# A change to a kernel

A Trainium2 kernel in raw Bass. Each change is traced through the code before it is run; then its result is given, and at the end why.

## The inputs

The reference program's inputs, by name, type and shape:

~~~text
x: float32 [8, 256, 512]
ctx_2048: float32 [8, 256, 512]
L0_attn_Wq: float32 [16, 512, 32]
L0_attn_bq: float32 [16, 32]
L0_attn_Wk: float32 [16, 512, 32]
L0_attn_bk: float32 [16, 32]
L0_attn_Wv: float32 [16, 512, 32]
L0_attn_bv: float32 [16, 32]
L0_attn_Wo: float32 [512, 512]
L0_attn_bo: float32 [512]
L0_xattn_ssm_kernel: float32 [32, 512]
L0_xattn_D: float32 [32]
L0_ffn_router_weight: float32 [8, 512]
L0_ffn_gate_up_proj: float32 [8, 704, 512]
L0_ffn_down_proj: float32 [8, 512, 352]
L0_ffn_sh_gate_w: float32 [1408, 512]
L0_ffn_sh_up_w: float32 [1408, 512]
L0_ffn_sh_down_w: float32 [512, 1408]
L0_ffn_shared_gate_w: float32 [1, 512]
L1_attn_Wq: float32 [512, 512]
L1_attn_bq: float32 [512]
L1_attn_Wk: float32 [512, 128]
L1_attn_bk: float32 [128]
L1_attn_Wv: float32 [512, 128]
L1_attn_bv: float32 [128]
L1_attn_Wo: float32 [512, 512]
L1_attn_bo: float32 [512]
L1_xattn_Wq: float32 [512, 512]
L1_xattn_bq: float32 [512]
L1_xattn_Wk: float32 [512, 512]
L1_xattn_bk: float32 [512]
L1_xattn_Wv: float32 [512, 512]
L1_xattn_bv: float32 [512]
L1_xattn_Wo: float32 [512, 512]
L1_xattn_bo: float32 [512]
L1_ffn_w_gate: float32 [2048, 512]
L1_ffn_w_up: float32 [2048, 512]
L1_ffn_w_down: float32 [512, 2048]
~~~

## The kernel

This version passes the check below. Parts that the changes do not touch are left out, as marked.

~~~python
from contextlib import ExitStack
import numpy as np
import concourse.bass as bass
from concourse import mybir
from concourse.alu_op_type import AluOpType as ALU
F32 = mybir.dt.float32
F32R = mybir.dt.float32r
BF16 = mybir.dt.bfloat16
I32 = mybir.dt.int32
F8 = mybir.dt.float8e4
ACT = mybir.ActivationFunctionType
AX_X = mybir.AxisListType.X
# ... lines 13 to 29 left out
        self.eng, self.sem, self.it, self.n, self.k = eng, sem, it, per_iteration, 0
# ... lines 31 to 34 left out
    def after(self, k=None):
# ... lines 36 to 50 left out
    def sem(self, name):
        self.sems.append(self.nc.alloc_semaphore(name=f"{self.tag}_{name}"))
        return self.sems[-1]
# ... lines 54 to 79 left out
            nc.gpsimd.tensor_copy(c.ident16[:, :], c.ident[:, :]).then_inc(c.filled, 1)
def wait(eng, sem, count):
    if not isinstance(count, int) or count > 0:
        eng.wait_ge(sem, count)
def attention(nc, c, tag, kind, x_in, x_out, w, zero_x=None, zero_y=None):
    gqa, cross = kind == "gqa", kind == "cross"
    causal = not cross
    scale = 1.0 if gqa else DH ** -0.5
    out_scale = D ** -0.5 if gqa else 1.0
    KV = 4 * DH if gqa else D
    J = DH // 2
    with ExitStack() as ctx:
        room = Room(nc, ctx, tag)
        sb, sem = room.sb, room.sem
        names = ["wq", "wkv", "wo"] if gqa else ["wv", "wq", "wk", "wo"]
        width = {"wq": D, "wk": D, "wv": D, "wkv": 2 * KV, "wo": D}
        W = {n: (sb(n + "_hi", [P, KC, width[n]], F32R), sb(n + "_lo", [P, KC, width[n]], F32R)) for n in names}
        stage = sb("stage", [P, 2, KC, D], F32)
        bo_row = sb("bo_row", [P, D], F32)
        if gqa:
            bq_row = sb("bq_row", [P, D], F32)
            bkv_row = sb("bkv_row", [P, 2 * KV], F32)
            cos = sb("cos", [P, NT, J], F32)
            sin = sb("sin", [P, NT, J], F32)
        else:
            bq_col = sb("bq_col", [P, KC], F32)
            bk_col = sb("bk_col", [P, KC], F32)
            bv_row = sb("bv_row", [P, D], F32)
        x_sb = sb("x_sb", [P, NT, D], F32)
        xr_sb = sb("xr_sb", [P, NT, D], F32)
        xT = (sb("xT_hi", [P, KC, T], F32R), sb("xT_lo", [P, KC, T], F32R))
        if cross:
            c_sb = sb("c_sb", [P, KC, T], F32)
            cT = (sb("cT_hi", [P, KC, T], F32R), sb("cT_lo", [P, KC, T], F32R))
        else:
            cT = xT
        qT = sb("qT", [P, KC, T], BF16 if gqa else F32)
        kT = sb("kT", [P, NG, T], BF16 if gqa else F32)
        if gqa:
            q_sb = sb("q_sb", [P, NT, D], F32)
            qc_sb = sb("qc_sb", [P, NT, D], F32)
            qs_sb = sb("qs_sb", [P, NT, D], F32)
            q16 = sb("q16", [P, NT, D], BF16)
            k_sb = sb("k_sb", [P, NT, KV], F32)
            kc_sb = sb("kc_sb", [P, NT, KV], F32)
            ks_sb = sb("ks_sb", [P, NT, KV], F32)
            k16 = sb("k16", [P, NT, NG, HG, DH], BF16)
        v_new = sb("v_new", [P, NT, KV], F32)
        v_sb = sb("v_sb", [P, NT, KV], F32)
        v_last = sb("v_last", [P, NT, KV // NG], F32)
        p_sb = sb("p_sb", [P, 2, HG, NT, T], F32)
        pT_sb = sb("pT_sb", [P, 2, HG, 512], F32)
        nmax = sb("nmax", [P, HG, NT], F32)
        rowsum = sb("rowsum", [P, HG, NT], F32)
        rsum = sb("rsum", [P, 2, HG, NT], F32)
        oT = (sb("oT_hi", [P, KC, T], F32R), sb("oT_lo", [P, KC, T], F32R))
        r_sb = sb("r_sb", [P, NT, D], F32)
        stats = sb("stats", [P, NT, 6], F32)
        mv = sb("mv", [P, NT, 2], F32)
        veps = sb("veps", [P, NT], F32)
        rstd = sb("rstd", [P, NT], F32)
        shift = sb("shift", [P, NT], F32)
        y_sb = sb("y_sb", [P, NT, D], F32)
        s_ps = room.ps("s_ps", [P, HG, 512], F32)
        job_ps = room.ps("job_ps", [P, 2, 512], F32)
        ring_ps = room.ps("ring_ps", [P, 2, 512], F32)
        w_in = [sem(f"w_in{n}") for n in range(len(names))]
        w_hi, w_lo = sem("w_hi"), sem("w_lo")
        small_in = sem("small_in")
        x_loaded, xr_loaded, xr_ready, xr_used = sem("x_loaded"), sem("xr_loaded"), sem("xr_ready"), sem("xr_used")
        c_loaded, c_hi, c_lo = sem("c_loaded"), sem("c_hi"), sem("c_lo")
        job_full = sem("job_full")
        job_hi = sem("job_hi")
        job_done, job_copied = sem("job_done"), sem("job_copied")
        scaled, crossed, rotated = [[sem(f"{n}_{part}") for part in ("q0", "q1", "k0", "k1")] for n in ("scaled", "crossed", "rotated")]
        v_ready, v_last_ready = sem("v_ready"), sem("v_last_ready")
        s_full, max_ready, exp_ready = sem("s_full"), sem("max_ready"), sem("exp_ready")
        normed, o_hi = sem("normed"), sem("o_hi")
        ring_full, dve_emptied, act_emptied = sem("ring_full"), sem("dve_emptied"), sem("act_emptied")
        stats_ready, var_ready, rstd_ready = sem("stats_ready"), sem("var_ready"), sem("rstd_ready")
        y_ready, y_stored = sem("y_ready"), sem("y_stored")
        inverted, mean_ready, shift_ready = sem("inverted"), sem("mean_ready"), sem("shift_ready")
        spare = sem("spare")
        zero = zero_x is not None
        if zero:
            zeros = sb("zeros", [P, 4, D], F32)
            zeros_ready, zeroed = sem("zeros_ready"), sem("zeroed")
            rows_x = zero_x.rearrange("(b m p q) d -> b m p q d", b=B, p=P, q=4)
            rows_y = zero_y[2 * TOKENS:2 * TOKENS + B * 2 * P, :].rearrange("(b p q) d -> b p q d", b=B, q=2)
            assert rows_x.shape[1] == 2 and 2 * TOKENS + B * 2 * P >= UNITS * ROWS
        PAIRS = [slice(0, 2), slice(2, 4)]
        keys = [P if causal and tt == 0 else T for tt in range(NT)]
        place = [0, keys[0]]
        if gqa:
            JOBS = [([("Q", 0)], [("Q", 1)]),
                    ([("Y", 0)], [("Y", 1)]),
                    ([("KV", 0)], [("KV", 1), ("N", 0)]),
                    ([("TQ", 0)], [("TK", 0), ("N", 1)])]
            FIRST = [("X", 0), ("X", 1), ("Q", 0), ("Q", 1), ("KV", 0), ("KV", 1), ("TQ", 0), ("TK", 0), ("N", 0), ("N", 1)]
        else:
            JOBS = [([("QK", 0)], [("V", 0)]),
                    ([("Y", 0)], [("Y", 1)]),
                    ([("QK", 1)], [("QK", 2)]),
                    ([("V", 1)], [("QK", 3), ("N", 0), ("N", 1)])]
            FIRST = [("X", 0), ("X", 1), ("V", 0), ("V", 1), ("QK", 0), ("QK", 1), ("QK", 2), ("QK", 3), ("N", 0), ("N", 1)]
        STEADY = [j for step in JOBS for slot in step for j in slot]
        LAST_V = ("KV", 1) if gqa else ("V", 1)
        def copied_of(jobs):
            return sum(what in ("TQ", "TK") for what, i in jobs)
        class Round:
            def __init__(self, b, units=True, has_next=True, has_prev=True, has_x=True):
                self.b, self.units, self.has_next, self.has_prev = b, units, has_next, has_prev
                self.has_x = has_next and has_x
                has = {"Y": has_prev, "N": self.has_x}
                self.jobs = [j for j in (STEADY if units or not has_next else FIRST) if has.get(j[0], has_next)]
                early = len(FIRST) + len(STEADY) - 2
                if not units and has_next:
                    self.base = 0
                elif not has_prev:
                    self.base = len(FIRST)
                elif has_next:
                    self.base = early + (b - 1) * len(STEADY)
                else:
                    self.base = early + (B - 2) * len(STEADY) - 2 + (0 if units else 2)
                c = copied_of(FIRST)
                self.copied = ((b + 1) * c if units or has_next else B * c) if c else 0
                if not units and has_next:
                    self.done_base = 0
                elif not has_prev:
                    self.done_base = len(FIRST) - c
                elif has_next:
                    self.done_base = early - 2 * c + (b - 1) * (len(STEADY) - c)
                else:
                    self.done_base = early - 2 * c + (B - 2) * (len(STEADY) - c) - 2 + (0 if units else 2)
            def count(self, job):
                return self.base + self.jobs.index(job) + 1
            def wait_done(self, eng, n):
                n = max(n, 0)
                by_act = copied_of(self.jobs[:n])
                wait(eng, job_done, self.done_base + n - by_act)
                if gqa:
                    wait(eng, job_copied, self.copied + by_act)
            def done(self, job):
                n = self.jobs.index(job) + 1
                return self.done_base + n - copied_of(self.jobs[:n])
            def done_before(self, job):
                if isinstance(self.b, int) and self.b <= 1:
                    before = FIRST if self.b == 0 else Round(0, has_prev=False).jobs
                elif not self.has_next:
                    before = Round(2, has_x=False).jobs
                else:
                    before = STEADY
                n = before.index(job) + 1
                return self.done_base + (n - copied_of(before[:n]) - (len(before) - copied_of(before)))
            def count_x(self, job):
                return (self.b + (2 if job[0] == "N" else 1)) * NT + job[1] + 1
            def bank(self, job):
                if self.units:
                    return job_ps[:, self.jobs.index(job) % 2, :], 1
                return s_ps[:, self.jobs.index(job) % 4, :], 3
        def rounds(eng, run):
            run(Round(-1, units=False, has_prev=False))
            run(Round(0, has_prev=False))
            run(Round(1))
# ... lines 244 to 281 left out
        def _(sp):
# ... lines 283 to 287 left out
            def run(r):
                if not r.units and r.has_next:
                    load(0)
                    for n, name in enumerate(names):
                        if n >= 2:
                            sp.wait_ge(w_lo, n - 1)
                        sp.dma_start(stage[:, n % 2, :, 0:width[name]],
                                     w[name].rearrange("(k p) n -> p k n", p=P)).then_inc(w_in[n], 16)
                        if n == 0:
                            sp.dma_start(bo_row[:, :], row_of(w["bo"], D)).then_inc(small_in, 16)
                            if gqa:
                                sp.dma_start(bq_row[:, :], row_of(w["bq"], D)).then_inc(small_in, 16)
                                sp.dma_start(bkv_row[:, :], row_of(w["bkv"], 2 * KV)).then_inc(small_in, 16)
                                sp.dma_start(cos[:, :, :], w["cos"].rearrange("(t p) j -> p t j", p=P)).then_inc(small_in, 16)
                                sp.dma_start(sin[:, :, :], w["sin"].rearrange("(t p) j -> p t j", p=P)).then_inc(small_in, 16)
                            else:
                                sp.dma_start(bq_col[:, :], w["bq"].rearrange("(k p) -> p k", p=P),
                                             allow_slow_non_contiguous=True).then_inc(small_in, 16)
                                sp.dma_start(bk_col[:, :], w["bk"].rearrange("(k p) -> p k", p=P),
                                             allow_slow_non_contiguous=True).then_inc(small_in, 16)
                                sp.dma_start(bv_row[:, :], row_of(w["bv"], D)).then_inc(small_in, 16)
                if r.has_x:
                    sp.wait_ge(job_full, r.base if r.units else r.count(("X", 1)))
                    load(r.b + 2)
                if r.units:
                    wait(sp, xr_used, r.b)
                    sp.dma_start(xr_sb[:, :, :], batch_of(x_rows, r.b)).then_inc(xr_loaded, 16)
                    if zero:
                        if isinstance(r.b, int) and r.b == 0:
                            sp.wait_ge(zeros_ready, 1)
                        for m in range(2):
                            sp.dma_start(rows_x[bass.ds(r.b, 1), m].rearrange("o p q d -> (o p) q d"), zeros[:, :, :]).then_inc(zeroed, 16)
                        sp.dma_start(rows_y[bass.ds(r.b, 1)].rearrange("o p q d -> (o p) q d"), zeros[:, 0:2, :]).then_inc(zeroed, 16)
                if r.has_prev:
                    sp.wait_ge(y_ready, r.b)
                    sp.dma_start(batch_of(y_rows, r.b - 1), y_sb[:, :, :]).then_inc(y_stored, 16)
            rounds(sp, run)
            sp.wait_ge(y_stored, 16 * B)
            if zero:
                sp.wait_ge(zeroed, 48 * B)
        @block.gpsimd
        def _(pool):
            if zero:
                nc.gpsimd.memset(zeros[:, :, :], 0.0).then_inc(zeros_ready, 1)
            pool.wait_ge(small_in, 80 if gqa else 64)
            VG = KV // NG
            def run(r):
                b = r.b
                def normalise(g, p, b):
                    pool.wait_ge(inverted, (b * NG + g) * 2 + p + 1)
                    pool.sem_inc(spare, 1)
                    for h in range(HG)[PAIRS[p]]:
                        for tt in range(NT):
                            x = p_sb[:, g % 2, h, tt, 0:keys[tt]]
                            last = nc.gpsimd.tensor_scalar(x, x, rsum[:, g % 2, h, tt:tt + 1], out_scale, ALU.mult, ALU.mult)
                    last.then_inc(normed, 1)
                def context_lo(b):
                    pool.wait_ge(c_hi, b + 1)
                    nc.gpsimd.tensor_tensor(cT[1][:, :, :], c_sb[:, :, :], cT[0][:, :, :].bitcast(F32),
                                            ALU.subtract).then_inc(c_lo, 1)
                def times_sin(part):
                    t = part % NT
                    src, dst, heads = (q_sb, qs_sb, H) if part < NT else (k_sb, ks_sb, NG)
                    pool.wait_ge(job_done, r.done(("Q" if part < NT else "KV", t)))
                    x = src[:, t, :].rearrange("p (h r j) -> p h r j", r=2, j=J)
                    s = dst[:, t, :].rearrange("p (h r j) -> p h r j", r=2, j=J)
                    sn = sin[:, t:t + 1, :].to_broadcast([P, heads, J])
                    nc.gpsimd.tensor_tensor(s[:, :, 0, :], x[:, :, 1, :], sn, ALU.mult)
                    nc.gpsimd.tensor_tensor(s[:, :, 1, :], x[:, :, 0, :], sn, ALU.mult).then_inc(crossed[part], 1)
                def take_values():
                    pool.wait_ge(job_done, r.done_before(LAST_V))
                    if r.has_prev:
                        pool.wait_ge(ring_full, ring_at("out", NG - 2, 0, b - 1)[0] + 1)
                    wait(pool, v_last_ready, b)
                    pool.sem_inc(spare, 1)
                    nc.gpsimd.tensor_copy(v_sb[:, :, 0:KV - VG], v_new[:, :, 0:KV - VG]).then_inc(v_ready, 1)
                    nc.gpsimd.tensor_copy(v_last[:, :, :], v_new[:, :, KV - VG:KV]).then_inc(v_ready, 1)
                def take_last_values():
                    if r.has_prev:
                        pool.wait_ge(ring_full, ring_at("out", NG - 1, 0, b - 1)[0] + 1)
                    pool.wait_ge(v_ready, 2 * b + 2)
                    pool.sem_inc(spare, 1)
                    nc.gpsimd.tensor_copy(v_sb[:, :, KV - VG:KV], v_last[:, :, :]).then_inc(v_last_ready, 1)
                def root():
                    pool.wait_ge(var_ready, b)
                    nc.gpsimd.tensor_tensor(rstd[:, :], veps[:, :], c.half[:, 0:NT], ALU.pow).then_inc(rstd_ready, 1)
                def residual():
                    pool.wait_ge(xr_loaded, 16 * b + 16)
                    for t in range(NT):
                        nc.gpsimd.tensor_tensor(xr_sb[:, t, :], xr_sb[:, t, :], bo_row[:, :], ALU.add).then_inc(xr_ready, 1)
                if not r.units:
                    if r.has_next:
                        if cross:
                            context_lo(0)
                        if gqa:
                            for part in range(4):
                                times_sin(part)
                        if cross:
                            context_lo(1)
                    if r.has_prev:
                        normalise(NG - 1, 1, b - 1)
                        root()
                    return
                for g in range(NG):
                    if g:
                        normalise(g - 1, 1, b)
                    elif r.has_prev:
                        normalise(NG - 1, 1, b - 1)
                    if g == 0:
                        take_values()
                    if g == 1:
# ... lines 399 to 410 stand in the diff
                            times_sin(0)
                        if g == 2:
                            times_sin(3)
                if cross and r.has_x:
                    context_lo(b + 2)
            rounds(pool, run)
        @block.tensor
        def _(pe):
            def run(r):
                b = r.b
                def transposed(out, t, src):
                    for k in range(KC):
                        last = nc.tensor.transpose(out[:, k * P:(k + 1) * P], src[:, t, k * P:(k + 1) * P], c.ident[:, :])
                    return last
                def project_t(out, name, srcT, j):
                    for k in range(KC):
                        last = mm3(nc, out, [a[:, k, j * P:(j + 1) * P] for a in W[name]],
                                   [a[:, k, :] for a in srcT], k == 0, k == KC - 1)
                    return last
                def project(out, name, srcT, t):
                    for k in range(KC):
                        last = mm3(nc, out, [a[:, k, t * P:(t + 1) * P] for a in srcT],
                                   [a[:, k, :] for a in W[name]], k == 0, k == KC - 1)
                    return last
                def turn16(out, src):
                    out = out.bitcast(BF16).rearrange("p (k t) -> p k t", t=T)
                    for t in range(NT):
                        for k in range(KC):
                            last = nc.tensor.transpose(out[:, k, t * P:(t + 1) * P], src[:, t, k * P:(k + 1) * P],
                                                       c.ident16[:, :])
                    return last
                def weights(name):
                    if not r.units:
                        pe.wait_ge(w_lo, names.index(name) + 1)
                def do(job):
                    if job not in r.jobs:
                        return
                    what, i = job
                    out, held = r.bank(job)
                    r.wait_done(pe, r.jobs.index(job) - held)
                    if what in ("V", "QK", "Q", "KV"):
                        if r.units:
                            r.wait_done(pe, 0)
                        else:
                            pe.wait_ge(job_done, r.done(("X", i if what == "V" else 1)))
                    if what in ("X", "N"):
                        if i == 0:
                            pe.wait_ge(x_loaded, (r.count_x(job) - 1) // NT * 16 + 16 if not r.units else b * 16 + 48)
                        last = transposed(out, i, x_sb)
                    elif what == "V":
                        weights("wv")
                        if cross and i == 0:
                            pe.wait_ge(c_lo, b + 2)
                        last = project(out, "wv", cT, i)
                    elif what == "Q":
                        weights("wq")
                        last = project(out, "wq", xT, i)
                    elif what == "KV":
                        weights("wkv")
                        last = project(out[:, 0:2 * KV], "wkv", xT, i)
                    elif what == "Y":
                        weights("wo")
                        if i == 0:
                            wait_emptied(pe, "out", NG - 1, 0, b - 1, back=-1, only_last=True)
                        last = project(out, "wo", oT, i)
                    elif what == "QK":
                        weights("wk")
                        if cross and i == 0:
                            pe.wait_ge(c_lo, b + 2)
                        project_t(out[:, 0:T], "wq", xT, i)
                        last = project_t(out[:, T:2 * T], "wk", cT, i)
                    elif what == "TQ":
                        for part in range(2):
                            pe.wait_ge(rotated[part], b + 2)
                        last = turn16(out, q16[:, :, :])
                    elif what == "TK":
                        for part in range(2, 4):
                            pe.wait_ge(rotated[part], b + 2)
                        last = turn16(out, k16[:, :, :, :, :].rearrange("p t g h d -> p t (g h d)"))
                    last.then_inc(job_full, 1)
                def scores(g):
                    if g == 0 and not r.has_prev:
                        r.wait_done(pe, 0)
                    if gqa and g == 0:
                        pe.wait_ge(job_copied, r.copied)
                    if not gqa:
                        pe.wait_ge(job_done, r.done_before(("QK", g)))
                    for pairs in ([[0], [1]] if gqa else [[0, 1]]):
# ... lines 499 to 520 left out
                def values(g, b):
# ... lines 522 to 527 left out
                    for s in range(NT):
# ... lines 529 to 531 left out
                        for h in range(HG):
                            v0 = g * DH if gqa else (g * HG + h) * DH
# ... lines 534 to 537 left out
                if not r.units:
                    if r.has_prev:
# ... lines 540 to 548 left out
                for g in range(NG):
                    if r.has_prev or not out_at(g)[1]:
                        values(out_at(g)[0], b - out_at(g)[1])
                    scores(g)
                    for n, slot in enumerate(JOBS[g]):
                        if r.has_prev or not turned_at(g)[1]:
# ... lines 555 to 559 left out
        def _(act):
            def run(r):
# ... lines 562 to 602 left out
                if not r.units:
                    if r.has_prev:
# ... lines 605 to 607 left out
                    if r.has_next:
                        if cross:
                            split_context(0)
                        for n, name in enumerate(names):
# ... lines 612 to 614 left out
                            if n == 0:
                                split_x(("X", 0))
                                split_x(("X", 1))
                                act.wait_ge(small_in, 80 if gqa else 64)
                        if cross:
                            split_context(1)
                        if gqa:
# ... lines 622 to 626 left out
                for g in range(NG):
                    for p in range(2):
                        exponentials(g, p)
                        if r.has_prev or not turned_at(g)[1]:
# ... lines 631 to 638 left out
                if r.has_prev:
# ... lines 640 to 642 left out
        def _(dve):
            def run(r):
                b = r.b
                def empty(job):
                    if job not in r.jobs or job[0] in ("TQ", "TK"):
                        return
                    what, i = job
                    ps, _ = r.bank(job)
                    dve.wait_ge(job_full, r.count(job))
                    if what in ("X", "N"):
                        dve.wait_ge(job_hi, r.count_x(job))
                        dst = [a[:, :, i * P:(i + 1) * P] for a in xT]
                        last = nc.vector.tensor_tensor(dst[1], ps.rearrange("p (k t) -> p k t", t=P),
                                                       dst[0].bitcast(F32), ALU.subtract)
                    elif what == "QK":
                        nc.vector.tensor_scalar(qT[:, i, :], ps[:, 0:T], bq_col[:, i:i + 1], scale, ALU.add, ALU.mult)
                        last = nc.vector.tensor_scalar(kT[:, i, :], ps[:, T:2 * T], bk_col[:, i:i + 1], None, ALU.add)
                    elif what == "V":
                        wait(dve, v_ready, 2 * b + 2)
                        last = nc.vector.tensor_tensor(v_new[:, i, :], ps, bv_row[:, :], ALU.add)
                    elif what == "Q":
                        last = nc.vector.tensor_tensor(q_sb[:, i, :], ps, bq_row[:, :], ALU.add)
                    elif what == "KV":
                        wait(dve, v_ready, 2 * b + 2)
                        for dst, n in ((k_sb, slice(0, KV)), (v_new, slice(KV, 2 * KV))):
                            last = nc.vector.tensor_tensor(dst[:, i, :], ps[:, n], bkv_row[:, n], ALU.add)
                    elif what == "Y":
                        if i == 0:
                            dve.wait_ge(xr_ready, b * NT)
                            wait(dve, y_ready, b - 1)
                        last = nc.vector.tensor_tensor(r_sb[:, i, :], ps, xr_sb[:, i, :], ALU.add)
                    last.then_inc(job_done, 1)
                def times_cos(part):
                    t = part % NT
                    dve.wait_ge(job_done, r.done(("Q" if part < NT else "KV", t)))
                    src, dst, heads = (q_sb, qc_sb, H) if part < NT else (k_sb, kc_sb, NG)
                    x = src[:, t, :].rearrange("p (h j) -> p h j", j=J)
                    d = dst[:, t, :].rearrange("p (h j) -> p h j", j=J)
                    nc.vector.tensor_tensor(d, x, cos[:, t:t + 1, :].to_broadcast([P, 2 * heads, J]),
                                            ALU.mult).then_inc(scaled[part], 1)
                def rotate(part):
                    dve.wait_ge(crossed[part], b + 2)
                    dve.wait_ge(scaled[part], b + 2)
                    t = part % NT
                    for i, op in ((0, ALU.subtract), (1, ALU.add)):
                        if part < NT:
                            some = [a[:, t, :].rearrange("p (h r j) -> p h r j", r=2, j=J)[:, :, i, :]
                                    for a in (q16, qc_sb, qs_sb)]
                            last = nc.vector.tensor_tensor(*some, op)
                        else:
                            some = [a[:, t, :].rearrange("p (g r j) -> p g r j", r=2, j=J)[:, :, i, :].unsqueeze(2)
                                    .to_broadcast([P, NG, HG, J]) for a in (kc_sb, ks_sb)]
                            last = nc.vector.tensor_tensor(k16[:, t, :, :, i * J:(i + 1) * J], *some, op)
                    last.then_inc(rotated[part], 1)
                def row_max(g):
                    for p, pair in enumerate(PAIRS):
                        dve.wait_ge(s_full, (b * NG + g) * 2 + p + 1)
                        if causal:
                            for tt in range(NT):
                                last = nc.vector.tensor_reduce(nmax[:, pair, tt:tt + 1], s_ps[:, pair, place[tt]:place[tt] + keys[tt]],
                                                               AX_X, ALU.max, negate=True)
                        else:
                            last = nc.vector.tensor_reduce(nmax[:, pair, :], s_ps[:, pair, :].rearrange("p a (t s) -> p a t s", s=T),
                                                           AX_X, ALU.max, negate=True)
                        last.then_inc(max_ready, 1)
                def invert(g, p):
                    dve.wait_ge(exp_ready, (b * NG + g) * 2 + p + 1)
                    nc.vector.reciprocal(rsum[:, g % 2, PAIRS[p], :], rowsum[:, PAIRS[p], :]).then_inc(inverted, 1)
                def copy_turned(g, p, b):
                    h = range(HG)[PAIRS[p]][0]
                    at, bank = ring_at("turned", g, h, b)
                    dve.wait_ge(ring_full, at + 1)
                    nc.vector.tensor_copy(pT_sb[:, g % 2, h, 0:PT_COLS], ring_ps[:, bank, 0:PT_COLS]).then_inc(dve_emptied, 1)
                def split_out(g, b):
                    at, bank = ring_at("out", g, 0, b)
                    dve.wait_ge(ring_full, at + 1)
                    o = ring_ps[:, bank, 0:T]
                    nc.vector.tensor_copy(oT[0][:, g, :], o).then_inc(o_hi, 1)
                    dve.wait_ge(o_hi, b * NG + g + 1)
                    nc.vector.tensor_tensor(oT[1][:, g, :], o, oT[0][:, g, :].bitcast(F32), ALU.subtract).then_inc(dve_emptied, 1)
                def layernorm(stage_of):
                    if not r.has_prev:
                        return
                    if stage_of == 0:
                        dve.wait_ge(job_done, r.done(("Y", NT - 1)))
                        for t in range(NT):
                            last = nc.vector.bn_stats(stats[:, t, :], r_sb[:, t, :])
                        last.then_inc(stats_ready, 1)
                    elif stage_of == 1:
                        dve.wait_ge(stats_ready, b)
                        dve.sem_inc(xr_used, 1)
                        for t in range(NT):
                            last = nc.vector.bn_aggr(mv[:, t, :], stats[:, t, :])
                        last.then_inc(mean_ready, 1)
                    elif stage_of == 2:
                        dve.wait_ge(mean_ready, b)
                        nc.vector.tensor_scalar(veps[:, :], mv[:, :, 1], LN_EPS, None, ALU.add).then_inc(var_ready, 1)
                    elif stage_of == 3:
                        dve.wait_ge(rstd_ready, b)
                        nc.vector.scalar_tensor_tensor(shift[:, :], mv[:, :, 0], -1.0, rstd[:, :], ALU.mult,
                                                       ALU.mult).then_inc(shift_ready, 1)
                if not r.units:
                    if r.has_prev:
                        split_out(NG - 2, b - 1)
                        copy_turned(NG - 1, 0, b - 1)
                        copy_turned(NG - 1, 1, b - 1)
                        split_out(NG - 1, b - 1)
                    if r.has_next:
                        for n, name in enumerate(names):
                            dve.wait_ge(w_hi, n + 1)
                            nc.vector.tensor_tensor(W[name][1][:, :, :], stage[:, n % 2, :, 0:width[name]],
                                                    W[name][0][:, :, :].bitcast(F32), ALU.subtract).then_inc(w_lo, 1)
                            if n == 0:
                                empty(("X", 0))
                                empty(("X", 1))
                                dve.wait_ge(small_in, 80 if gqa else 64)
                    for job in r.jobs:
                        if job[0] != "X":
                            empty(job)
                        if job[0] in ("Q", "KV"):
                            times_cos(job[1] + (NT if job[0] == "KV" else 0))
                        if job == ("KV", 1):
                            for part in range(4):
                                rotate(part)
                    if r.has_prev:
                        for i in range(4):
                            layernorm(i)
                    return
                for g in range(NG):
# ... lines 772 to 786 stand in the diff
                                times_cos(NT + job[1])
                        if rope and (g, n) == (0, 1):
                            times_cos(0)
                            times_cos(1)
# ... lines 791 to 801 stand in the diff
LC = D // P
CH, CW = 32, 8
CX = CW + CW // 2 - 1
PAD = P - 1
def convolution(nc, c, tag, x_in, x_out, kernels, gains, keys, strips, route):
    with ExitStack() as outer:
        room = Room(nc, outer, tag)
        sb, sem = room.sb, room.sem
        x_sb = sb("x_sb", [P, B * NT, D], F32)
        qT = sb("qT", [P, LC, CH, CX, B], F32)
        oT = sb("oT", [P, LC, B, CH, CW], F32)
        y_rows = x_out.rearrange("(n p) d -> n p d", p=P)
        N = B * NT
        with ExitStack() as ctx:
            room = Room(nc, ctx, tag + "b")
            sb, sem = room.sb, room.sem
            taps = sb("taps", [CH, PAD + D], F32)
            taps_hl = (sb("taps_hi", [CH, PAD + D], F32R), sb("taps_lo", [CH, PAD + D], F32R))
            gain = sb("gain", [CH, 1], F32)
            x_batches = x_in.rearrange("(b t p) d -> b p t d", p=P, t=NT)
            x_loaded = [sem(f"x_loaded{u}") for u in range(2)]
            turned, copied = sem("turned"), sem("copied")
            taps_in, gained, taps_hi, taps_lo, taps_out = [sem(n) for n in ("taps_in", "gained", "taps_hi", "taps_lo", "taps_out")]
            W = CW * B
            HALF = CW // 2
            COLS = HALF * W + W // 2
            strip = (sb("strip_hi", [P, 2, D], F32R), sb("strip_lo", [P, 2, D], F32R))
            k_sb = sb("k_sb", [P, 2, LC, CX, B], F32)
            kk = sb("kk", [P, 2, LC, COLS], F32)
            kk_hl = (sb("kk_hi", [P, 2, LC, COLS], F32R), sb("kk_lo", [P, 2, LC, COLS], F32R))
            ROWS_SB = HALF + 1
            terms = sb("terms", [P, LC, ROWS_SB * W], F32)
            y_ps = room.ps("y_ps", [P, 2, LC, 512], F32)
            t_ps = [y_ps[:, u, 0, :].rearrange("p (k t) -> p k t", t=P) for u in range(2)]
            strip_in = [sem(f"strip_in{u}") for u in range(2)]
            k_in = [sem(f"k_in{u}") for u in range(2)]
            wrapped = sem("wrapped")
            multiplied, hi, lo = sem("multiplied"), sem("hi"), sem("lo")
            y_full, weighted, closed = sem("y_full"), sem("weighted"), sem("closed")
            threes, twos, one, summed = sem("threes"), sem("twos"), sem("one"), sem("summed")
            block = ctx.enter_context(nc.Block())
            def windows(ap, first, count):
                return bass.AP(ap.tensor, ap.offset + first * B, [list(d) for d in ap.ap[:-1]] + [[B, count], [1, W]])
            @block.sync
            def _(sp):
                def keys_of(h, u):
                    sp.dma_start(k_sb[:, u].rearrange("p k i b -> p (k i b)"),
                                 keys[bass.ds(h, 1)].rearrange("o p k i b -> (o p) (k i b)")).then_inc(k_in[u], 16)
                sp.dma_start(taps[:, :], kernels).then_inc(taps_in, 16)
                sp.dma_start(gain[:, :], gains.rearrange("(h o) -> h o", o=1)).then_inc(taps_in, 16)
                for u in range(2):
                    sp.dma_start(x_sb[:, u * NT:(u + 1) * NT, :], x_batches[u]).then_inc(x_loaded[u], 16)
                    keys_of(u, u)
                with sp.Fori(1, B // 2) as i:
                    for u in range(2):
                        b = i * 2 + u
                        sp.wait_ge(x_loaded[u], i * 16)
                        sp.dma_start(x_sb[:, bass.ds(b * NT, NT), :],
                                     x_batches[bass.ds(b, 1)].rearrange("o p t d -> (o p) t d")).then_inc(x_loaded[u], 16)
                sp.wait_ge(taps_lo, 1)
                for a in range(2):
                    sp.dma_start(strips[a], taps_hl[a][:, :].bitcast(F32)).then_inc(taps_out, 16)
                with sp.Fori(1, CH // 2) as i:
                    for u in range(2):
                        h = i * 2 + u
                        sp.wait_ge(multiplied, h - 1)
                        keys_of(h, u)
                sp.wait_ge(taps_out, 32)
            @block.gpsimd
            def _(pool):
                pool.wait_ge(taps_in, 32)
                nc.gpsimd.tensor_tensor(taps[:, PAD:PAD + 1], taps[:, PAD:PAD + 1], gain[:, :], ALU.add).then_inc(gained, 1)
                pool.wait_ge(taps_hi, 1)
                nc.gpsimd.tensor_tensor(taps_hl[1][:, :], taps[:, :], taps_hl[0][:, :].bitcast(F32), ALU.subtract).then_inc(taps_lo, 1)
                def multiply(h, times, u):
                    pool.wait_ge(k_in[u], times * 16 + 16)
                    pool.wait_ge(lo, h + 1)
                    k = k_sb[:, u].rearrange("p k i b -> p k (i b)")
                    nc.gpsimd.tensor_tensor(kk[:, u, :, 0:HALF * W].rearrange("p k (d n) -> p k d n", n=W),
# ... lines 881 to 1006 left out
            before = sb("before", [P, P], BF16)
# ... lines 1008 to 1208 left out
        sb, ps, sem = room.sb, room.ps, room.sem
# ... lines 1210 to 1281 left out
        sb, sem = room.sb, room.sem
# ... lines 1283 to 1347 left out
def moe(nc, c, tag, x_in, x_out, w, sorted_x, sorted_y, shared_sum, mx_weights, mx_quantised, route):
# ... lines 1349 to 1352 left out
        sb, sem = room.sb, room.sem
# ... lines 1354 to 1521 left out
        sb, sem = room.sb, room.sem
# ... lines 1523 to 1655 left out
    with ExitStack() as ctx:
        room = Room(nc, ctx, tag + "g")
        sb, sem = room.sb, room.sem
# ... lines 1659 to 1683 left out
        def _(pool):
# ... lines 1685 to 1689 left out
            def root(m):
                pool.wait_ge(var_ready, m + 1)
                two = slice(2 * m, 2 * m + 2)
                nc.gpsimd.tensor_tensor(rstd[:, two], veps[:, two], c.half[:, 0:2], ALU.pow).then_inc(rstd_ready, 1)
            LAG = 3
            for m in range(N // 2 + LAG):
# ... lines 1696 to 1698 left out
                if m >= LAG:
                    root(m - LAG)
# ... lines 1701 to 1757 left out
def mx_ffn(nc, c, tag, x_in, x_out, weights):
# ... lines 1759 to 1761 left out
    with ExitStack() as outer:
# ... lines 1763 to 1814 left out
        with ExitStack() as ctx:
# ... lines 1816 to 1849 left out
            measured, averaged, idle = sem("measured"), sem("averaged"), sem("idle")
# ... lines 1851 to 1886 left out
            def _(pool):
# ... lines 1888 to 1892 left out
                def steps(n, u, twice_before=True, after=True):
                    for j in range(NJ):
# ... lines 1895 to 1897 left out
                        if j == 1 and twice_before:
                            root(n - 2)
                def root(n):
                    pool.wait_ge(var_ready, n + 1)
                    nc.gpsimd.tensor_tensor(rstd[:, :], veps[:, :], c.half[:, 0:1], ALU.pow).then_inc(rstd_ready, 1)
# ... lines 1903 to 1910 left out
                root(N - 2)
                root(N - 1)
# ... lines 1913 to 2011 left out
            def _(dve):
# ... lines 2013 to 2028 left out
                def clamp(a, sems, s):
                    dve.wait_ge(sems["divided"], s + 1)
                    dve.sem_inc(idle, 1)
                    nc.vector.tensor_scalar(q8[:, a, :], fine[:, a, :], 7.5 / 64, -7.5 / 64, ALU.min, ALU.max,
                                            saturate=False).then_inc(sems["clamped"], 1)
                def rescale(a, sems, s, dst, done):
                    dve.wait_ge(sems["clamped"], s + 1)
                    dve.sem_inc(idle, 1)
# ... lines 2037 to 2041 left out
                def rescale_chunk(n, j):
                    wait(dve, i_copied, n * NJ + j - 1)
                    dve.sem_inc(idle, 1)
                    rescale(j % 2, i_step, n * NJ + j, iq[:, j, :], i_quant)
                def rescale_x(n):
                    wait(dve, x_turned, n)
                    dve.sem_inc(idle, 1)
# ... lines 2049 to 2056 left out
                def average(n):
                    dve.wait_ge(measured, n + 1)
                    dve.sem_inc(idle, 1)
# ... lines 2060 to 2165 left out
def build(nc, dram, out):
    with ExitStack() as ctx:
# ... lines 2168 to 2181 left out
        attention(nc, c, "gqa", "gqa", x[3], x[4], part("gqa_"))
        attention(nc, c, "cross", "cross", x[4], x[5], part("cross_"))
        mx_ffn(nc, c, "mx", x[5], x[6], mx_quantised)
def kernel(**inputs):
# ... lines 2186 to 2189 left out
    for prefix, laid_out in (("mha_", attention_layout("mha", a)), ("conv_", convolution_layout(a)),
                             ("moe_", moe_layout(a)), ("gqa_", attention_layout("gqa", a)),
# ... lines 2192 to 2201 left out
~~~

## The check

Each version is built for the chip and then run in the instruction-level simulator with its race detector on. The run must end, and the outputs must be finite and agree with the reference within bounds. A version can fail by a data race, a semaphore race, a deadlock, NaN or inf, wrong values, a read of memory that it has not written, or a refusal by the build. The simulator fills memory that was never written with NaN and refuses most reads of bytes that still belong to an earlier tile.

## Change 1, to the kernel above

~~~diff
--- before.py
+++ after.py
@@ -399,12 +399,12 @@
                         take_last_values()
                         if gqa and r.has_next:
                             times_sin(1)
+                    if g == (2 if gqa else 3):
+                        residual()
                     if g == 2 and gqa and r.has_next:
                         times_sin(2)
-                    if g == 3:
-                        if r.has_prev:
-                            root()
-                        residual()
+                    if g == 3 and r.has_prev:
+                        root()
                     normalise(g, 0, b)
                     if gqa and r.has_next:
                         if g == 0:
@@ -772,15 +772,14 @@
                     if r.has_prev or not out_at(g)[1]:
                         split_out(out_at(g)[0], b - out_at(g)[1])
                     row_max(g)
-                    if g == 3:
-                        layernorm(2)
                     rope = gqa and r.has_next
                     for n, slot in enumerate(JOBS[g]):
                         if r.has_prev or not turned_at(g)[1]:
                             copy_turned(turned_at(g)[0], n, b - turned_at(g)[1])
+                        if rope and (g, n) == (3, 0):
+                            rotate(2)
+                            rotate(3)
                         invert(g, n)
-                        if rope and (g, n) == (3, 0):
-                            rotate(3)
                         for job in slot:
                             empty(job)
                             if rope and job[0] == "KV":
@@ -791,11 +790,11 @@
                         if rope and (g, n) == (1, 1):
                             rotate(0)
                             rotate(1)
-                    if g == 2:
-                        layernorm(0)
-                        layernorm(1)
-                        if rope:
-                            rotate(2)
+                        if (g, n) == (2, 0):
+                            layernorm(0)
+                        if (g, n) == (3, 0):
+                            layernorm(1)
+                            layernorm(2)
                     if g == 3:
                         layernorm(3)
             rounds(dve, run)
~~~

### Trace

1. Hunks in order.
 - Pool hunk: `residual()` moves. For `gqa` it runs at `g == 2`, ahead of `times_sin(2)` and `normalise(2, 0, b)`. For the other kinds it stays at `g == 3` but now precedes `root()`. It touches `xr_sb`, `bo_row`, `xr_loaded` and `xr_ready`. `root()` touches `veps`, `rstd`, `var_ready` and `rstd_ready`.
 - Vector hunk A: `layernorm(2)` leaves its place after `row_max(3)`. `rotate(2)` and `rotate(3)` go to (3, 0), between `copy_turned` and `invert(3, 0)`. They touch `k16`, `kc_sb`, `ks_sb`, `crossed`, `scaled` and `rotated`.
 - Vector hunk B: `layernorm(0)` moves to the end of slot (2, 0), and `layernorm(1)` and `layernorm(2)` to the end of slot (3, 0). `rotate(2)` leaves the end of `g == 2`. These touch `stats`, `mv`, `veps`, `stats_ready`, `mean_ready`, `var_ready` and `xr_used`.

2. `layernorm(0)` at (2, 0). It waits for `job_done` at `r.done(("Y", NT - 1))`. Both Y jobs stand in `JOBS[1]`, and the Vector queue emptied them in `g == 1`. Nothing from `g == 2` is needed. Its input `r_sb` is rewritten only by the next round's Y, which waits for `y_ready`. The closing line is `dve.wait_ge(job_done, r.done(("Y", NT - 1)))`.

3. `layernorm(1)` and `layernorm(2)` back to back. A same-engine read after write needs a wait or an explicit drain on VectorE; the automatic DRAIN does not make it safe, as the Trainium skill's VectorE page says. `bn_stats` to `bn_aggr` has `stats_ready >= b`, and `bn_aggr` to the add has `mean_ready >= b`. With one increment per round from round 1 onward, round b brings each to b. Data order holds. `veps` from round b-1 was read by a `root()` whose `rstd_ready` the Vector queue awaited in `layernorm(3)` of round b-1, so its overwrite is ordered too.

4. Can `root()` on Pool still meet its wait in MHA or cross? It waits for `var_ready >= b`. The Vector queue reaches that add after `copy_turned` at (3, 0), `invert(3, 0)` and `empty(("V", 1))`.
 - The epilogue order (`split_out(NG - 2)`, both `copy_turned(NG - 1, ...)`, `split_out(NG - 1)`) indicates that the turned group lags by one and the output group by two. The definitions of `turned_at` and `out_at` are left out.
 - On that reading, the copy at (3, 0) needs group 2, pair 0, normalised in Pool's `g == 2` pass.
 - `invert(3, 0)` needs `exp_ready` of group 3, for which no printed line asks `normalise(3, 0, b)`.
 - V 1 needs `v_ready` 2b+2, given by `take_values` at `g == 0`.
 No cycle is seen. The first two parts rest partly on unprinted lines.

5. Who releases the data that `residual()` waits for? Pool: `pool.wait_ge(xr_loaded, 16 * b + 16)`. Sync in round b: `wait(sp, xr_used, r.b)` and then the load into `xr_sb` with `.then_inc(xr_loaded, 16)`. The only printed increment of `xr_used` is `dve.sem_inc(xr_used, 1)` in stage 1 of `layernorm`, which returns at once when `has_prev` is false. The values are:
 - Round 0: the count is 0, `wait` with 0 emits nothing, the load runs, and `xr_loaded` becomes 16. `residual()` wants 16 and proceeds.
 - Round 1: Sync wants `xr_used >= 1`, and the first increment is round 1's own `layernorm(1)`. `residual()` wants 32.
 - A middle round b: Sync wants b, given by round b's own `layernorm(1)`.
 So `residual()` in round b depends on `layernorm(1)` of that same round.

6. MHA and cross with that dependence, round 1. Pool at `g == 3` first runs `normalise(2, 1, 1)` and then waits in `residual()`. The Vector queue must pass (3, 0) up to `layernorm(1)`. By step 4 it needs nothing that Pool issues after `residual()`. `xr_used` becomes 1, `xr_loaded` 32, `residual()` runs, and then `root()` finds `var_ready` 1. `layernorm(3)` at the end of `g == 3` gets `rstd_ready` 1. The new order of the two calls is harmless here.

7. GQA, round 1, where `has_prev` and `has_next` are both true. Does the moved `residual()` still find `layernorm(1)` reachable? Pool's order at `g == 2` is now `normalise(1, 1, 1)`, `residual()`, `times_sin(2)`, `normalise(2, 0, 1)`, `times_sin(3)`. The Vector queue's order at (3, 0) is `copy_turned`, `rotate(2)`, `rotate(3)`, `invert(3, 0)`, jobs, `layernorm(1)`.
 - `rotate(2)` begins with `dve.wait_ge(crossed[2], b + 2)`, that is 3.
 - The increments of `crossed[2]` are one from the prologue round -1, one from round 0 and one from round 1, all by `times_sin(2)`. After round 0 the value is 2.
 - The third comes from Pool's `times_sin(2)` of round 1, which stands behind `residual()`.
 The chain is: `residual()` waits for `xr_loaded` 32; Sync waits for `xr_used` 1; that increment stands behind `rotate(2)`; `rotate(2)` waits for `crossed[2]` 3; that stands behind `residual()` on Pool. The cycle is closed using printed lines alone.

8. Could an engine overtake its queue and break it? The Trainium skill's PSUM page calls the Vector and GpSimd queues strict FIFO, and the waits here are explicit instructions in each engine's stream. The `sem_inc` of `xr_used` comes after the `rotate(2)` wait in program order. Sync's wait also precedes its load in program order. No overtaking releases the chain.

9. A second edge for the same cycle: `rotate(3)` wants `crossed[3]` 3 from `times_sin(3)`, also after `residual()`. By the lag of step 4, `copy_turned` at (3, 0) would already wait for group 2, pair 0, whose `normed` increment follows `residual()` too. Before the change, `layernorm(1)` ended `g == 2` ahead of both `rotate(2)` and the (3, 0) copy, while `residual()` stood at Pool's `g == 3`, after all those releases.

10. Other places. `rotate(2)` now writes `k16` later, but `TK` in `JOBS[3]` slot 1 still waits for `rotated[2]` and `rotated[3]` at b + 2. Moving `rotate` ahead of `invert` alters no bytes they share. `xr_ready` counts stay at NT per round, so the next Y's `b * NT` would be met. No new operand or allocation appears, and no build rule is touched.

11. Weighing. The MHA and cross orders hold on the printed lines, and no race or bad value is found that would come earlier. In the GQA layer, round 1, Pool, Sync and Vector wait on one another on every schedule. A left-out increment of `xr_used` could break the cycle only by being earlier than the printed one, and the counts of step 5 already fit the printed increment alone. The forecast is a deadlock, met in the GQA attention at its second batch.

Verdict before the run: it deadlocks (chance of passing: 3 in 100).

### Result

The version deadlocked.

~~~text
DeadlockException: Deadlock detected!
simulate(): machine quiescent with 22 timeline(s) still parked — deadlock:
  core 0 I-10078: parked on SemWait { wait: SyncWait { sync_type: semaphore, id: 137, ant_name: Some("gqa_ring_full"), wait_mode: sem_ge_imm, wait_value: Some(32), wait_reg: None }, receive_overhead_ns: 8 }
  core 0 I-10631: parked on SemWait { wait: SyncWait { sync_type: semaphore, id: 137, ant_name: Some("gqa_ring_full"), wait_mode: sem_ge_imm, wait_value: Some(31), wait_reg: None }, receive_overhead_ns: 7 }
  core 0 I-7823: parked on SemWait { wait: SyncWait { sync_type: semaphore, id: 110, ant_name: Some("gqa_xr_used"), wait_mode: sem_ge_imm, wait_value: Some(1), wait_reg: None }, receive_overhead_ns: 0 }
[cut]
~~~

## Trying a fix

Step 7 found it: `gqa_xr_used` at 1 is Sync's round 1 wait. The two `gqa_ring_full` waits, 32 and 31, likely stall behind Pool; the rest is cut. The repair must raise `xr_used` before `rotate(2)`; slot (2, 1) does so and keeps the early `residual()`.

~~~diff
--- before.py
+++ after.py
@@ -793,6 +793,7 @@
                         if (g, n) == (2, 0):
                             layernorm(0)
+                        if (g, n) == (2, 1):
+                            layernorm(1)
                         if (g, n) == (3, 0):
-                            layernorm(1)
                             layernorm(2)
                     if g == 3:
~~~

Slot (2, 1) needs Pool only up to `normalise(1, 1, b)`, likely by the turned group's lag of one, and that precedes `residual()`. Then `xr_used` frees Sync's load, and Pool reaches `times_sin(2)` and `times_sin(3)` for the rotates. All counts per round stay equal, and `mean_ready` still guards `layernorm(2)`. The remaining risk is a left-out wait on Tensor or Scalar at group 2, or a race that the deadlock hid. Chance of passing: 87 in 100.

The patched version passed the check.

The run confirms that the ring is gone and that no hidden race appeared; the patched version was not run on a chip. The patch cures the fault. `layernorm(1)` returns to its old point in the queue for all kinds, although MHA and cross did not need that. "The repair must raise `xr_used` before `rotate(2)`" is too strong: `residual()` back at `g == 3` would also open this ring. That slot (2, 1) needs nothing later from Pool rests partly on left-out lines.

## Why change 1 failed

The rule comes from the code: a wait ends only if its missing increment does not stand, through any queue, behind that same wait. Before the change, `layernorm(1)` stood at the end of the Vector queue's `g == 2`, ahead of `rotate(2)`, and Pool asked for the residual only at `g == 3`, behind `times_sin(2)` and `times_sin(3)`. A chip would hang too, since the Trainium skill's hang page names unsatisfiable semaphore waits as a cause.

The trace in hindsight. The forecast was right. Steps 5 and 7 decided it and hold: the cycle closes on printed lines. Step 7 led with `rotate(2)`, while the parks on `gqa_ring_full` suggest that Vector stopped one call earlier, at the `copy_turned` edge of step 9. Steps 4 and 9 rested on the inferred lag of the left-out `turned_at` and `out_at`. The result settles step 11's doubt about an unseen increment of `xr_used`: the semaphore never reached 1. The printed part of the failing run's message says nothing of step 6's cross order. The patched version passed, but it moved `layernorm(1)` for MHA and cross too, so its pass does not test their order in step 6 as it stood.

To carry over. When a call that waits for a load is moved earlier on one queue, or the release of that load's buffer later on another, follow the release back through every wait ahead of it, and check that none is met by work queued behind the moved call.
